# Attention phase: how the per-head `el` score loads are divided between the Sync and Scalar DMA queues

A Trainium2 kernel in raw Bass, reviewed for correctness before it was run.

## The reference

~~~python
import numpy as np
import jax
import jax.numpy as jnp
def _softmax(x, axis=-1):
    return jax.nn.softmax(x, axis=axis)
def _gelu(x):
    return jax.nn.gelu(x, approximate=True)
def _silu(x):
    return jax.nn.silu(x)
def _sigmoid(x):
    return jax.nn.sigmoid(x)
def _layernorm(x, axis=-1, eps=1e-05):
    m = jnp.mean(x, axis=axis, keepdims=True)
    v = jnp.var(x, axis=axis, keepdims=True)
    return (x - m) / jnp.sqrt(v + eps)
def _scatter_add(tgt, idx, src, axis=0):
    return tgt.at[idx].add(src)
def _segment_sum(src, seg, n):
    return jax.ops.segment_sum(src, seg, n)
kernel_name = 'mk_gnn_ffn_d2_gnn_r16_7dde6c'
def setup_inputs(seed: int=0):
    np.random.seed(seed)
    _w = jnp.asarray
    def _rec_inputs():
        import jax
        import jax.numpy as jnp
        _gk = jax.random.key(seed)
        x = -0.0003713 + 1 * jax.random.normal(jax.random.fold_in(_gk, 1), (3125, 256), jnp.float32)
        _s = jax.random.randint(jax.random.fold_in(_gk, 2), (50000,), 0, 3125, jnp.int32)
        _d = jax.random.randint(jax.random.fold_in(_gk, 3), (50000,), 0, 3125, jnp.int32)
        _loop = jnp.arange(3125, dtype=jnp.int32)
        src = jnp.concatenate([_s, _d, _loop])
        dst = jnp.concatenate([_d, _s, _loop])
        _o = jnp.argsort(dst, stable=True)
        src = src[_o]
        dst = dst[_o]
        edge_attr_8 = 0.000735704 + 1.0001 * jax.random.normal(jax.random.fold_in(_gk, 12), (103125, 8), jnp.float32)
        return (x, src, dst, edge_attr_8)
    x, src, dst, edge_attr_8 = _rec_inputs()
    def _L0_gnn_setup():
        import jax, jax.numpy as jnp
        import numpy as np
        from jax.ops import segment_max, segment_sum
        N_NODES = 3125
        N_EDGES = 50000
        IN_CH = 256
        HEADS = 8
        OUT_CH = 32
        NEG_SLOPE = 0.2
        EPS = 1e-16
        key = jax.random.key(seed)
        k1, k2, k3, k4, k5 = jax.random.split(key, 5)
        x = jax.random.normal(k1, (N_NODES, IN_CH), dtype=jnp.float32)
        edge_index = jax.random.randint(k2, (2, N_EDGES), 0, N_NODES, dtype=jnp.int64)
        W = jax.random.normal(k3, (HEADS * OUT_CH, IN_CH), dtype=jnp.float32) * (1.0 / np.sqrt(IN_CH))
        a_left = jax.random.normal(k4, (HEADS, OUT_CH), dtype=jnp.float32) * (1.0 / np.sqrt(OUT_CH))
        a_right = jax.random.normal(k5, (HEADS, OUT_CH), dtype=jnp.float32) * (1.0 / np.sqrt(OUT_CH))
        return {'x': x, 'edge_index': edge_index, 'W': W, 'a_left': a_left, 'a_right': a_right}
    _L0_gnn_all = _L0_gnn_setup()
    _L0_gnn_in = {k: v for k, v in _L0_gnn_all.items() if k in ('W', 'a_left', 'a_right')}
    del _L0_gnn_all
    def _L0_ffn_setup():
        import jax, jax.numpy as jnp
        import numpy as np
        D_MODEL = 256
        N_EXPERTS = 16
        HIDDEN = 512
        SCALE = 0.02
        key = jax.random.key(seed)
        ks = jax.random.split(key, 5)
        x = jax.random.normal(ks[0], (4, 512, D_MODEL), dtype=jnp.float32)
        gate_w = jax.random.normal(ks[1], (D_MODEL, N_EXPERTS), dtype=jnp.float32) * SCALE
        gate_b = jnp.zeros((N_EXPERTS,), dtype=jnp.float32)
        w1 = jax.random.normal(ks[2], (N_EXPERTS, D_MODEL, HIDDEN), dtype=jnp.float32) * SCALE
        w2 = jax.random.normal(ks[3], (N_EXPERTS, D_MODEL, HIDDEN), dtype=jnp.float32) * SCALE
        w3 = jax.random.normal(ks[4], (N_EXPERTS, HIDDEN, D_MODEL), dtype=jnp.float32) * SCALE
        return {'x': x, 'gate_w': gate_w, 'gate_b': gate_b, 'w1': w1, 'w2': w2, 'w3': w3}
    _L0_ffn_all = _L0_ffn_setup()
    _L0_ffn_in = {k: v for k, v in _L0_ffn_all.items() if k in ('gate_w', 'gate_b', 'w1', 'w2', 'w3')}
    del _L0_ffn_all
    def _L1_gnn_setup():
        import jax, jax.numpy as jnp
        import numpy as np
        N = 1250
        E = 20000
        D_IN = 256
        D_H = 256
        D_E = 8
        NEG_SLOPE = 0.2
        def gat_conv(x, src, dst, W, a_src, a_dst, b):
            h = x @ W
            s = h @ a_src
            d = h @ a_dst
            alpha = jax.nn.leaky_relu(s[src] + d[dst], NEG_SLOPE)
            n = h.shape[0]
            m = jax.ops.segment_max(alpha, dst, num_segments=n)
            ex = jnp.exp(alpha - m[dst])
            denom = jax.ops.segment_sum(ex, dst, num_segments=n)
            w = ex / (denom[dst] + 1e-16)
            out = jax.ops.segment_sum(h[src] * w[:, None], dst, num_segments=n)
            return out + b
        key = jax.random.key(seed)
        ks = jax.random.split(key, 12)
        x = jax.random.normal(ks[0], (N, D_IN), jnp.float32)
        edge_index = jax.random.randint(ks[1], (2, E), 0, N, dtype=jnp.int32)
        edge_attr = jax.random.normal(ks[2], (E, D_E), jnp.float32)
        batch = jnp.zeros((N,), jnp.int32)
        def gat_params(k, d_in):
            k1, k2, k3 = jax.random.split(k, 3)
            W = jax.random.normal(k1, (d_in, D_H), jnp.float32) * (1.0 / np.sqrt(d_in))
            a_s = jax.random.normal(k2, (D_H,), jnp.float32) * 0.1
            a_d = jax.random.normal(k3, (D_H,), jnp.float32) * 0.1
            b = jnp.zeros((D_H,), jnp.float32)
            return (W, a_s, a_d, b)
        W1, as1, ad1, b1 = gat_params(ks[3], D_IN)
        W2, as2, ad2, b2 = gat_params(ks[4], D_H)
        W3, as3, ad3, b3 = gat_params(ks[5], D_H)
        return dict(x=x, edge_index=edge_index, edge_attr=edge_attr, batch=batch, W1=W1, as1=as1, ad1=ad1, b1=b1, W2=W2, as2=as2, ad2=ad2, b2=b2, W3=W3, as3=as3, ad3=ad3, b3=b3)
    _L1_gnn_all = _L1_gnn_setup()
    _L1_gnn_in = {k: v for k, v in _L1_gnn_all.items() if k in ('W1', 'as1', 'ad1', 'b1', 'W2', 'as2', 'ad2', 'b2', 'W3', 'as3', 'ad3', 'b3')}
    del _L1_gnn_all
    def _L1_ffn_setup():
        import jax, jax.numpy as jnp
        import numpy as np
        B, S, D = (8, 256, 256)
        H = 4 * D
        CAPACITY = 0.5
        key = jax.random.key(seed)
        ks = jax.random.split(key, 6)
        x = jax.random.normal(ks[0], (B, S, D), dtype=jnp.float32)
        attention_mask = jnp.zeros((B, 1, 1, S), dtype=jnp.float32)
        wr = jax.random.normal(ks[1], (D, 1), dtype=jnp.float32) * 0.02
        br = jnp.zeros((1,), dtype=jnp.float32)
        w1 = jax.random.normal(ks[2], (D, H), dtype=jnp.float32) * 0.02
        b1 = jnp.zeros((H,), dtype=jnp.float32)
        w2 = jax.random.normal(ks[3], (H, D), dtype=jnp.float32) * 0.02
        b2 = jnp.zeros((D,), dtype=jnp.float32)
        return {'x': x, 'attention_mask': attention_mask, 'wr': wr, 'br': br, 'w1': w1, 'b1': b1, 'w2': w2, 'b2': b2}
    _L1_ffn_all = _L1_ffn_setup()
    _L1_ffn_in = {k: v for k, v in _L1_ffn_all.items() if k in ('attention_mask', 'wr', 'br', 'w1', 'b1', 'w2', 'b2')}
    del _L1_ffn_all
    return {'x': x, 'src': src, 'dst': dst, 'edge_attr_8': edge_attr_8, 'L0_gnn_W': _L0_gnn_in['W'], 'L0_gnn_a_left': _L0_gnn_in['a_left'], 'L0_gnn_a_right': _L0_gnn_in['a_right'], 'L0_ffn_gate_w': _L0_ffn_in['gate_w'], 'L0_ffn_gate_b': _L0_ffn_in['gate_b'], 'L0_ffn_w1': _L0_ffn_in['w1'], 'L0_ffn_w2': _L0_ffn_in['w2'], 'L0_ffn_w3': _L0_ffn_in['w3'], 'L1_gnn_W1': _L1_gnn_in['W1'], 'L1_gnn_as1': _L1_gnn_in['as1'], 'L1_gnn_ad1': _L1_gnn_in['ad1'], 'L1_gnn_b1': _L1_gnn_in['b1'], 'L1_gnn_W2': _L1_gnn_in['W2'], 'L1_gnn_as2': _L1_gnn_in['as2'], 'L1_gnn_ad2': _L1_gnn_in['ad2'], 'L1_gnn_b2': _L1_gnn_in['b2'], 'L1_gnn_W3': _L1_gnn_in['W3'], 'L1_gnn_as3': _L1_gnn_in['as3'], 'L1_gnn_ad3': _L1_gnn_in['ad3'], 'L1_gnn_b3': _L1_gnn_in['b3'], 'L1_ffn_attention_mask': _L1_ffn_in['attention_mask'], 'L1_ffn_wr': _L1_ffn_in['wr'], 'L1_ffn_br': _L1_ffn_in['br'], 'L1_ffn_w1': _L1_ffn_in['w1'], 'L1_ffn_b1': _L1_ffn_in['b1'], 'L1_ffn_w2': _L1_ffn_in['w2'], 'L1_ffn_b2': _L1_ffn_in['b2']}
def reference(x, src, dst, edge_attr_8, L0_gnn_W, L0_gnn_a_left, L0_gnn_a_right, L0_ffn_gate_w, L0_ffn_gate_b, L0_ffn_w1, L0_ffn_w2, L0_ffn_w3, L1_gnn_W1, L1_gnn_as1, L1_gnn_ad1, L1_gnn_b1, L1_gnn_W2, L1_gnn_as2, L1_gnn_ad2, L1_gnn_b2, L1_gnn_W3, L1_gnn_as3, L1_gnn_ad3, L1_gnn_b3, L1_ffn_attention_mask, L1_ffn_wr, L1_ffn_br, L1_ffn_w1, L1_ffn_b1, L1_ffn_w2, L1_ffn_b2):
    import jax
    import jax.numpy as jnp
    def _L0_gnn_ref(x, edge_index, W, a_left, a_right):
        import jax, jax.numpy as jnp
        import numpy as np
        from jax.ops import segment_max, segment_sum
        N_NODES = 3125
        N_EDGES = 50000
        IN_CH = 256
        HEADS = 8
        OUT_CH = 32
        NEG_SLOPE = 0.2
        EPS = 1e-16
        N = x.shape[0]
        H, C = (HEADS, OUT_CH)
        loops = jnp.arange(N, dtype=edge_index.dtype)
        src = jnp.concatenate([edge_index[0], loops])
        dst = jnp.concatenate([edge_index[1], loops])
        Wh = (x @ W.T).reshape(N, H, C)
        e_left = jnp.einsum('nhc,hc->nh', Wh, a_left)
        e_right = jnp.einsum('nhc,hc->nh', Wh, a_right)
        e = e_left[src] + e_right[dst]
        e = jnp.where(e >= 0, e, NEG_SLOPE * e)
        e_max = segment_max(e, dst, num_segments=N)
        e_max = jnp.where(jnp.isfinite(e_max), e_max, 0.0)
        e_exp = jnp.exp(e - e_max[dst])
        denom = segment_sum(e_exp, dst, num_segments=N)
        alpha = e_exp / (denom[dst] + EPS)
        out = segment_sum(Wh[src] * alpha[:, :, None], dst, num_segments=N)
        return out.reshape(N, H * C)
    def _L0_ffn_ref(x, gate_w, gate_b, w1, w2, w3):
        import jax, jax.numpy as jnp
        import numpy as np
        D_MODEL = 256
        N_EXPERTS = 16
        HIDDEN = 512
        SCALE = 0.02
        n_experts = w1.shape[0]
        logits = jnp.einsum('bsd,de->bse', x, gate_w) + gate_b
        probs = jax.nn.softmax(logits, axis=-1)
        top_probs, top_idx = jax.lax.top_k(probs, 2)
        top_probs = top_probs / jnp.sum(top_probs, axis=-1, keepdims=True)
        dispatch = jnp.sum(jax.nn.one_hot(top_idx, n_experts, dtype=x.dtype) * top_probs[..., None], axis=-2)
        h1 = jnp.einsum('bsd,edh->bseh', x, w1)
        h2 = jnp.einsum('bsd,edh->bseh', x, w2)
        hidden = jax.nn.silu(h1) * h2
        expert_out = jnp.einsum('bseh,eho->bseo', hidden, w3)
        return jnp.einsum('bseo,bse->bso', expert_out, dispatch)
    def _L1_gnn_ref(x, edge_index, edge_attr, batch, W1, as1, ad1, b1, W2, as2, ad2, b2, W3, as3, ad3, b3):
        import jax, jax.numpy as jnp
        import numpy as np
        N = 1250
        E = 20000
        D_IN = 256
        D_H = 256
        D_E = 8
        NEG_SLOPE = 0.2
        def gat_conv(x, src, dst, W, a_src, a_dst, b):
            h = x @ W
            s = h @ a_src
            d = h @ a_dst
            alpha = jax.nn.leaky_relu(s[src] + d[dst], NEG_SLOPE)
            n = h.shape[0]
            m = jax.ops.segment_max(alpha, dst, num_segments=n)
            ex = jnp.exp(alpha - m[dst])
            denom = jax.ops.segment_sum(ex, dst, num_segments=n)
            w = ex / (denom[dst] + 1e-16)
            out = jax.ops.segment_sum(h[src] * w[:, None], dst, num_segments=n)
            return out + b
        norms = jnp.linalg.norm(x, axis=1, keepdims=True)
        norms = jnp.where(norms == 0, 1e-08, norms)
        x = x / norms
        loop = jnp.arange(N, dtype=edge_index.dtype)
        src = jnp.concatenate([edge_index[0], loop])
        dst = jnp.concatenate([edge_index[1], loop])
        x = jax.nn.gelu(gat_conv(x, src, dst, W1, as1, ad1, b1), approximate=False)
        x = jax.nn.gelu(gat_conv(x, src, dst, W2, as2, ad2, b2), approximate=False)
        x = jax.nn.gelu(gat_conv(x, src, dst, W3, as3, ad3, b3), approximate=False)
        return x
    def _L1_ffn_ref(x, attention_mask, wr, br, w1, b1, w2, b2):
        import jax, jax.numpy as jnp
        import numpy as np
        B, S, D = (8, 256, 256)
        H = 4 * D
        CAPACITY = 0.5
        b, s, d = x.shape
        weights = (jnp.einsum('bsd,do->bso', x, wr) + br)[..., 0]
        k = max(1, int(CAPACITY * s))
        kk = k - 1 if k > 1 else 1
        _, idx = jax.lax.top_k(weights, k)
        sel_idx = idx[:, :kk]
        sel = jnp.take_along_axis(x, sel_idx[:, :, None], axis=1)
        h = jax.nn.gelu(jnp.einsum('bkd,dh->bkh', sel, w1) + b1)
        y = jnp.einsum('bkh,hd->bkd', h, w2) + b2
        w_sel = jnp.take_along_axis(weights, sel_idx, axis=1)
        y = y * w_sel[..., None]
        batch_idx = jnp.arange(b)[:, None]
        processed = jnp.zeros_like(x).at[batch_idx, sel_idx].set(y)
        return processed + x
    edge_index = jnp.stack([src, dst])
    batch0 = jnp.zeros((3125,), jnp.int32)
    x = x + _L0_gnn_ref(_layernorm(x, axis=-1), edge_index, L0_gnn_W, L0_gnn_a_left, L0_gnn_a_right)
    x = x + _L0_ffn_ref(_layernorm(x, axis=-1)[None], L0_ffn_gate_w, L0_ffn_gate_b, L0_ffn_w1, L0_ffn_w2, L0_ffn_w3)[0]
    x = x + _L1_gnn_ref(_layernorm(x, axis=-1), edge_index, edge_attr_8, batch0, L1_gnn_W1, L1_gnn_as1, L1_gnn_ad1, L1_gnn_b1, L1_gnn_W2, L1_gnn_as2, L1_gnn_ad2, L1_gnn_b2, L1_gnn_W3, L1_gnn_as3, L1_gnn_ad3, L1_gnn_b3)
    x = x + _L1_ffn_ref(_layernorm(x, axis=-1)[None], L1_ffn_attention_mask, L1_ffn_wr, L1_ffn_br, L1_ffn_w1, L1_ffn_b1, L1_ffn_w2, L1_ffn_b2)[0]
    return x
_drawn_inputs = setup_inputs
def setup_inputs(seed=0):
    import zlib
    import numpy as np
    out = dict(_drawn_inputs(seed))
    spreads = {'L0_ffn_gate_b': (0.0, 0.754),
     'L1_gnn_b1': (0.0, 0.658),
     'L1_gnn_b2': (0.0, 0.302),
     'L1_gnn_b3': (0.0, 0.1),
     'L1_ffn_b1': (0.0, 0.8),
     'L1_ffn_b2': (0.0, 0.682)}
    factors = {'L0_ffn_gate_w': 3.738,
     'L0_ffn_w1': 3.483,
     'L0_ffn_w2': 3.447,
     'L0_ffn_w3': 3.437,
     'L1_gnn_W1': 8.0,
     'L1_gnn_as1': 8.0,
     'L1_gnn_ad1': 8.0,
     'L1_gnn_W2': 4.389,
     'L1_gnn_as2': 8.0,
     'L1_gnn_ad2': 8.0,
     'L1_gnn_as3': 8.0,
     'L1_gnn_ad3': 8.0,
     'L1_ffn_wr': 3.729,
     'L1_ffn_w1': 4.712,
     'L1_ffn_w2': 4.41}
    for name, (base, spread) in spreads.items():
        noise = np.random.default_rng([zlib.crc32(name.encode()), seed]).standard_normal(out[name].shape)
        drawn = base * np.exp(spread * noise) if base else spread * noise
        out[name] = jnp.asarray(drawn.astype(out[name].dtype))
    for name, factor in factors.items():
        out[name] = (out[name] * factor).astype(out[name].dtype)
    return out
~~~

## The kernel before

This version passed the check below.

Parts that the change does not touch are left out, as marked.

~~~python
import numpy as np
import concourse.bass as bass
from concourse import mybir
from contextlib import ExitStack
F32 = mybir.dt.float32
BF16 = mybir.dt.bfloat16
I32 = mybir.dt.int32
ALU = mybir.AluOpType
ACT = mybir.ActivationFunctionType
AX = mybir.AxisListType
P = 128
N = 3125
D = 256
E = 103125
HEADS, CH = 8, 32
NB = -(-N // P)
NP = NB * P
DL = 16
SA, SC = 8, 392
NS = SA * SC
assert NS >= N and DL * SA == P
WIN = NP // DL
WPB = P // DL
ET = -(-E // P)
EC = -(-ET // P)
GROUP = 6
LOOPS = ET + GROUP
ECOL = LOOPS + NB
SLOPE = 0.2
PAD = 4000.0
BIG = 1024.0
NEG = -1.0e30
WQ, WPQ = 2, WIN // 2
def new_semaphore(nc, g, name):
    s = nc.alloc_semaphore(name)
# ... lines 36 to 44 left out
class Chain:
    def __init__(self, eng, sem, base=0):
        self.eng, self.sem, self.base, self.n = eng, sem, base, 0
    def __call__(self, ins):
        ins.then_inc(self.sem, 1)
        self.n += 1
        return ins
    def wait(self):
        self.eng.wait_ge(self.sem, self.base + self.n)
@phase
def edges_phase(nc, g, src, dst):
    with ExitStack() as ctx:
        sb = lambda n, s, d=F32: ctx.enter_context(nc.sbuf_tensor(n, s, d))
        sem = lambda n: new_semaphore(nc, g, n)
# ... lines 59 to 75 left out
        psT = [ctx.enter_context(nc.psum_tensor(f"psT{i}", [P, 512], F32)) for i in range(2)]
# ... lines 77 to 84 left out
        def _(sp):
# ... lines 86 to 99 left out
            sp.dma_start(tmmB[:, :, :].rearrange("p a b -> p (a b)"),
                         g["mm_dram"].rearrange("a b -> (a b)").rearrange("(o n) -> o n", o=1).broadcast_to([P, 2 * EC * P])).then_inc(s_mmb, 16)
            sp.wait_ge(s_w, 1)
            for k in range(2):
# ... lines 104 to 139 left out
        def _(dve):
# ... lines 141 to 166 left out
            W = slice(0, WPQ)
# ... lines 168 to 207 left out
def adjacency_phase(nc, g):
    with ExitStack() as ctx:
        sb = lambda n, s, d=F32: ctx.enter_context(nc.sbuf_tensor(n, s, d))
        sem = lambda n: new_semaphore(nc, g, n)
        NG = GROUP + 1
        SS, AHEAD = 4, 2
# ... lines 214 to 227 left out
        ps = [ctx.enter_context(nc.psum_tensor(f"cnt{i}", [P, 512], F32)) for i in range(4)]
# ... lines 229 to 234 left out
        view = g["mask_dram"].rearrange("(w l) (a c) -> w (l a) c", l=DL, c=SC)
        load = lambda eng, row, w, most: eng.value_load(wt[0:1, row, bass.ds(w, 1)], min_val=0, max_val=most)
        def blocks(eng, windows):
            with eng.Fori(0, NB) as b:
                most = load(eng, 3, b, ET)
                with eng.If(most > 0):
                    windows(b, True)
                with eng.If(most < 1):
                    windows(b, False)
        @block.vector
# ... lines 245 to 319 left out
        def _(pool):
            nc.gpsimd.memset(wneg[:, 0:1], 0.0).then_inc(s_c, 1)
            def stage(b, j, wait=True):
# ... lines 323 to 331 left out
                pool.wait_ge(s_raw, w + 1)
                nc.gpsimd.tensor_tensor(st[:, s, 0, :], st[:, s, 0, :], wneg[:, s:s + 1].broadcast_to([P, NG]),
                                        ALU.add).then_inc(s_st, 1)
                n = (j + 1) % SS
# ... lines 336 to 359 left out
FULL = N // P
def load_nodes(eng, tile, rows, sem):
    eng.dma_start(tile[:, 0:FULL, :], rows[0:FULL * P, :].rearrange("(b p) f -> p b f", p=P)).then_inc(sem, 16)
    eng.dma_start(tile[0:N - FULL * P, FULL, :], rows[FULL * P:N, :]).then_inc(sem, 16)
def store_nodes(eng, tile, rows, sem):
    eng.dma_start(rows[0:FULL * P, :].rearrange("(b p) f -> p b f", p=P), tile[:, 0:FULL, :]).then_inc(sem, 16)
    eng.dma_start(rows[FULL * P:N, :], tile[0:N - FULL * P, FULL, :]).then_inc(sem, 16)
L1_LOOPS = 1250
@phase
def loops_phase(nc, g):
    M = N - L1_LOOPS
    Q = 15
    assert M % Q == 0 and M // Q <= P
    R = M // Q
    with ExitStack() as ctx:
        sb = lambda n, s, d=F32: ctx.enter_context(nc.sbuf_tensor(f"lp_{n}", s, d))
        sem = lambda n: new_semaphore(nc, g, f"lp_{n}")
# ... lines 377 to 379 left out
        flat = g["mask_dram"].rearrange("a b -> (a b)")
        start = L1_LOOPS * (NS + 1)
        diag = flat[start:start + M * (NS + 1)].rearrange("(r q s) -> r q s", q=Q, s=NS + 1)[:, :, 0:1]
        @block.sync
        def _(sp):
# ... lines 385 to 404 left out
def node_phase(nc, g, name, xt, x_in=None, y=None, y_in=None, x_out=None, unit=False, xn_out=None, layernorm=True):
    with ExitStack() as ctx:
        sb = lambda n, s, d=F32: ctx.enter_context(nc.sbuf_tensor(f"{name}_{n}", s, d))
        sem = lambda n: new_semaphore(nc, g, f"{name}_{n}")
        ps = [ctx.enter_context(nc.psum_tensor(f"{name}_ps{i}", [P, 512], F32)) for i in range(4)]
# ... lines 410 to 460 left out
                                                         scalar=0.0, op0=ALU.mult, op1=ALU.add,
                                                         accum_out=rs[:, 2, b:b + 1]))
                        c.wait()
                    else:
                        i.then_inc(s_n, 1)
                if unit:
                    nc.vector.tensor_scalar(rs[:, 0, :], rs[:, 2, :], 0.0, 1e-8, ALU.is_equal, ALU.mult).then_inc(s_mv, 1)
                    dve.wait_ge(s_sq, 2)
                    dve.wait_ge(s_mv, 2)
                    c(nc.vector.tensor_tensor(rs[:, 1, :], rs[:, 1, :], rs[:, 0, :], ALU.add))
                    c.wait()
                    c(nc.vector.reciprocal(rs[:, 1, :], rs[:, 1, :]))
                    c.wait()
                    for b in range(NB):
                        nc.vector.tensor_scalar(xn[:, b, :], xn[:, b, :], rs[:, 1, b:b + 1], None,
                                                ALU.mult).then_inc(s_n, 1)
            for b in range(NB):
                dve.wait_ge(s_T, b + 1)
                nc.vector.tensor_copy(xt[:, :, b * P:(b + 1) * P],
                                      ps[b % 4][:, 0:2 * P].rearrange("p (k n) -> p k n", k=2)).then_inc(s_xt, 1)
        @block.scalar
        def _(act):
            if layernorm:
                act.wait_ge(s_mv, 1)
                nc.scalar.activation(rs[:, 1, :], rs[:, 0, :], ACT.Sqrt).then_inc(s_sq, 1)
                if unit:
                    act.wait_ge(s_mv, 2)
                    nc.scalar.activation(rs[:, 1, :], rs[:, 2, :], ACT.Sqrt).then_inc(s_sq, 1)
        @block.tensor
        def _(pe):
            for b in range(NB):
                if layernorm:
                    pe.wait_ge(s_n, b + 1)
                if b >= 4:
                    pe.wait_ge(s_xt, b - 3)
                for k in range(2):
                    last = nc.tensor.transpose(ps[b % 4][:, k * P:(k + 1) * P], xn[:, b, k * P:(k + 1) * P],
                                               g["ident"][:, :])
                last.then_inc(s_T, 1)
@phase
def project_phase(nc, g, name, xt, hx, w, a_l, a_r, heads, w_is_out_in):
    R = D + heads
    with ExitStack() as ctx:
        sb = lambda n, s, d=F32: ctx.enter_context(nc.sbuf_tensor(f"{name}_{n}", s, d))
        sem = lambda n: new_semaphore(nc, g, f"{name}_{n}")
        wn = sb("wn", [P, 2, D])
        wT = sb("wT", [P, 2, D])
        A = sb("A", [P, 2, 2 * heads])
        wx = sb("wx", [P, 2, R])
        wl = sb("wl", [P, 2, heads])
        lr = sb("lr", [heads, 2, NP])
        ps = [ctx.enter_context(nc.psum_tensor(f"{name}_ps{i}", [P, 512], F32)) for i in range(4)]
        psl = [ctx.enter_context(nc.psum_tensor(f"{name}_psl{i}", [P, 512], F32)) for i in range(2)]
        s_z, s_a, s_w, s_T, s_Tc, s_A, s_wx, s_h, s_hc, s_l, s_lc, s_st = (
            sem(n) for n in ("s_z", "s_a", "s_w", "s_T", "s_Tc", "s_A", "s_wx", "s_h", "s_hc", "s_l", "s_lc", "s_st"))
        block = ctx.enter_context(nc.Block())
        io, oi = (wT, wn) if w_is_out_in else (wn, wT)
        HC = D // heads
        NL = -(-NP // 512)
        n_a = 2 * 2 * max(1, heads // 2)
        @block.sync
        def _(sp):
            sp.dma_start(wn[:, :, :], w.rearrange("(k p) n -> p k n", p=P)).then_inc(s_w, 16)
            sp.wait_ge(s_z, 1)
            for i, a in enumerate((a_l, a_r)):
                for k in range(2):
                    hh = max(1, heads // 2)
                    for j in range(hh):
                        m = P // hh
                        h = k * hh + j if heads > 1 else 0
                        fl = a if len(a.shape) == 1 else a.rearrange("h c -> (h c)")
                        sp.dma_start(A[j * m:(j + 1) * m, k, i * heads + h:i * heads + h + 1],
                                     fl[k * P + j * m:k * P + (j + 1) * m].rearrange("(p o) -> p o", o=1)).then_inc(s_a, 16)
            sp.wait_ge(s_lc, NL)
            sp.dma_start(g["el_dram"][0:heads, :, :], lr[:, :, :]).then_inc(s_st, 16)
            sp.wait_ge(s_st, 16)
        @block.tensor
        def _(pe):
            pe.wait_ge(s_w, 16)
            for k in range(2):
                for m in range(2):
                    last = nc.tensor.transpose(ps[k][:, m * P:(m + 1) * P], wn[:, m, k * P:(k + 1) * P], g["ident"][:, :])
                last.then_inc(s_T, 1)
            pe.wait_ge(s_Tc, 2)
            pe.wait_ge(s_a, 16 * n_a)
            for k in range(2):
                for m in range(2):
                    last = nc.tensor.matmul(ps[2 + k][:, 0:2 * heads], oi[:, m, k * P:(k + 1) * P], A[:, m, :],
                                            start=m == 0, stop=m == 1)
                last.then_inc(s_A, 1)
            pe.wait_ge(s_wx, 2)
            for q in range(NL):
                n = min(512, NP - q * 512)
                if q >= 2:
                    pe.wait_ge(s_lc, q - 1)
                for k in range(2):
                    last = nc.tensor.matmul(psl[q % 2][0:heads, 0:n], wl[:, k, :], xt[:, k, q * 512:q * 512 + n],
                                            start=k == 0, stop=k == 1)
                last.then_inc(s_l, 1)
            for b in range(NB):
                if b >= 4:
                    pe.wait_ge(s_hc, b - 3)
                for k in range(2):
                    last = nc.tensor.matmul(ps[b % 4][:, 0:R], xt[:, k, b * P:(b + 1) * P], wx[:, k, :],
                                            start=k == 0, stop=k == 1)
                last.then_inc(s_h, 1)
        @block.vector
        def _(dve):
            nc.vector.memset(A[:, :, :], 0.0).then_inc(s_z, 1)
            for k in range(2):
                dve.wait_ge(s_T, k + 1)
                nc.vector.tensor_copy(wT[:, k, :], ps[k][:, 0:D]).then_inc(s_Tc, 1)
            dve.wait_ge(s_Tc, 2)
            for k in range(2):
                dve.wait_ge(s_A, k + 1)
                nc.vector.tensor_copy(wl[:, k, :], ps[2 + k][:, 0:heads])
                nc.vector.tensor_scalar(wx[:, k, D:R], ps[2 + k][:, heads:2 * heads], 1.0 - SLOPE, None, ALU.mult)
                nc.vector.tensor_copy(wx[:, k, 0:D], io[:, k, :]).then_inc(s_wx, 1)
            for b in range(NB):
                dve.wait_ge(s_h, b + 1)
                nc.vector.tensor_copy(hx[:, b, 0:R], ps[b % 4][:, 0:R]).then_inc(s_hc, 1)
        @block.scalar
        def _(act):
            for q in range(NL):
                n = min(512, NP - q * 512)
                act.wait_ge(s_l, q + 1)
                nc.scalar.activation(lr[:, 0, q * 512:q * 512 + n], psl[q % 2][0:heads, 0:n], ACT.Copy, scale=-1.0)
                nc.scalar.activation(lr[:, 1, q * 512:q * 512 + n], psl[q % 2][0:heads, 0:n], ACT.Copy, scale=-SLOPE).then_inc(s_lc, 1)
TG = [7, 6, 6, 6]
T0 = [sum(TG[:i]) for i in range(4)]
CUT = T0[2] * P
assert sum(TG) * P >= NS > (sum(TG) - 1) * P
@phase
def attention_phase(nc, g, name, hx, y, heads, h0, H, body, bias=None, y_dram=None):
    HC = D // heads
    W = H * HC
    assert H == 1 or W == P
    MS = 2 if H > 1 else 3
    assert body % 3 == 0 and body % MS == 0
    with ExitStack() as ctx:
        sb = lambda n, s, d=F32: ctx.enter_context(nc.sbuf_tensor(f"{name}_{n}", s, d))
        sem = lambda n: new_semaphore(nc, g, f"{name}_{n}")
        el = sb("el", [P, H, 2, NS])
        sc = sb("scores", [P, 3, NS])
        mask = sb("mask", [P, MS, NS])
        pT = sb("probsT", [P, 2, 7 * P])
        nm = sb("negmax", [P, 3])
        den = sb("den", [P, 3, H, 2])
        rden = sb("rden", [P, 3, H])
        spare = sb("spare", [1, 1])
        bb = sb("bias", [P, D]) if bias is not None else None
        has = sb("has_edge", [P, NB]) if bias is not None else None
        psT = [ctx.enter_context(nc.psum_tensor(f"{name}_psT{i}", [P, 1024], F32)) for i in range(2)]
        psO = [ctx.enter_context(nc.psum_tensor(f"{name}_psO{i}", [P, 512], F32)) for i in range(3)]
        if H > 1:
            oT = sb("sumsT", [P, P])
            psY = ctx.enter_context(nc.psum_tensor(f"{name}_psY", [P, 512], F32))
        s_oT, s_yT = sem("s_oT"), sem("s_yT")
        names = ("s_leaky", "s_nm", "s_ex", "s_T", "s_ev", "s_mm", "s_sum", "s_rd", "s_has",
                 "s_y", "s_fin", "s_bias")
        s_lk, s_nm, s_ex, s_T, s_ev, s_mm, s_sum, s_rd, s_has, s_y, s_fin, s_bias = (
            sem(n) for n in names)
        s_mask = [sem(f"s_mask{i}") for i in range(body)]
        s_store, s_free = sem("s_store"), sem("s_free")
        s_el = [sem(f"s_el{h}") for h in range(H)]
        block = ctx.enter_context(nc.Block())
        LOOP = (NB - (1 if H > 1 else 2)) // body
        T_CREDIT, EV_CREDIT, MM_CREDIT, Y_CREDIT, NM_CREDIT = 12, 2, 2, 3, MS * H
        halves = (slice(0, CUT), slice(CUT, NS))
        def bodies(eng, emit):
            with eng.Fori(0, LOOP) as i:
                emit(i * body, body, False)
            emit(LOOP * body, NB - LOOP * body, True)
        def col(t, b, c):
            return t[:, bass.ds(b, 1), c:c + 1].rearrange("p o c -> p (o c)")
        @block.sync
        def _(sp):
            for h in range(H):
                sp.dma_start(el[:, h, :, :], g["el_dram"][h0 + h:h0 + h + 1, :, 0:NS].broadcast_to([P, 2, NS])).then_inc(s_el[h], 16)
            if bias is not None:
                sp.dma_start(bb[:, :], bias.rearrange("(o n) -> o n", o=1).broadcast_to([P, D])).then_inc(s_bias, 16)
            def emit(b, n, last):
                for i in range(n):
                    sp.wait_ge(s_nm, (b + i) * H + H)
                    sp.dma_start(mask[:, i % MS, :],
                                 g["mask_dram"][bass.ds((b + i) * P, P), :]).then_inc(s_mask[i % body], 16)
            bodies(sp, emit)
        if y_dram is not None:
            @block.gpsimd
            def _(pool):
                pool.sem_inc(s_free, 3)
                def emit(b, n, last):
                    for i in range(n):
                        pool.wait_ge(s_y, b + (i + 1 + Y_CREDIT))
                        nc.gpsimd.dma_start(y_dram[bass.ds((b + i) * P, P), h0 * HC:h0 * HC + W], y[:, i % 3, :]).then_inc(s_store, 16)
                        pool.wait_ge(s_store, (b + i) * 16 + 16)
                        pool.sem_inc(s_free, 1)
                bodies(pool, emit)
        @block.scalar
        def _(act):
            def exps(b, k, j):
                if j == 0:
                    act.wait_ge(s_nm, b * H + (k + 1 + NM_CREDIT))
                    if k % H == 0:
                        act.wait_ge(s_y, b + (k // H + 1))
                nc.scalar.activation(sc[:, k % 3, halves[j]], sc[:, k % 3, halves[j]], ACT.Exp, scale=-1.0,
                                     bias=nm[:, k % 3:k % 3 + 1], accum_out=den[:, k // H % 3, k % H, j:j + 1]).then_inc(s_ex, 1)
            def copy_out(b, k, gi):
                n = (b * H + k) * 4 + gi
                act.wait_ge(s_T, n + (T_CREDIT + 1))
                act.wait_ge(s_mm, n + (MM_CREDIT - 1))
                w = TG[gi] * P
                nc.scalar.activation(pT[:, gi % 2, 0:w], psT[gi % 2][:, 0:w], ACT.Copy).then_inc(s_ev, 1)
            def emit(b, n, last):
                U = n * H
                for k in range(U):
                    for gi in range(4):
                        copy_out(b, k, gi)
                        if gi % 2 == 1 and (not last or k + 1 < U):
                            exps(b, k + 1, gi // 2)
            exps(0, 0, 0)
            exps(0, 0, 1)
            bodies(act, emit)
            if bias is not None:
                act.wait_ge(s_y, NB + Y_CREDIT)
                nc.scalar.activation(y[:, :, :], y[:, :, :], ACT.Gelu).then_inc(s_fin, 1)
                act.wait_ge(s_fin, 1)
        @block.vector
        def _(dve):
            dve.sem_inc(s_y, Y_CREDIT)
            dve.sem_inc(s_nm, NM_CREDIT)
            if bias is not None:
                dve.wait_ge(s_bias, 16)
            def maxima(b, k):
                u = b * H + k
                c = k % 3
                if k % H == 0:
                    i = k // H
                    dve.wait_ge(s_mask[i % body], (b // body + i // body) * 16 + 16 if isinstance(b, int)
                                else b // body * 16 + (i // body * 16 + 16))
                if isinstance(b, int) and u < H:
                    dve.wait_ge(s_el[u], 16)
                dve.wait_ge(s_T, u * 4 + (T_CREDIT - 8))
                nc.vector.scalar_tensor_tensor(sc[:, c, :], el[:, k % H, 0, :], col(hx, b + k // H, D + h0 + k % H),
                                               el[:, k % H, 1, :], ALU.subtract, ALU.min).then_inc(s_lk, 1)
                dve.wait_ge(s_lk, u + 1)
                nc.vector.memset(spare[:, :], 0.0)
                nc.vector.tensor_tensor_reduce(out=sc[:, c, :], in0=sc[:, c, :], in1=mask[:, k // H % MS, :],
                                               scale=1.0, scalar=3.0e38, op0=ALU.add, op1=ALU.min,
                                               accum_out=nm[:, c:c + 1]).then_inc(s_nm, 1)
                if bias is not None:
                    dve.wait_ge(s_nm, u + (NM_CREDIT + 1))
                    nc.vector.tensor_scalar(has[:, bass.ds(b + k, 1)], nm[:, c:c + 1], -NEG / 2, None, ALU.is_lt)
            def finish(b, k):
                blk = b + k // H
                i = k // H % 3
                dve.wait_ge(s_ex, (b * H + k) * 2 + 2)
                nc.vector.tensor_tensor(rden[:, i, :], den[:, i, :, 0], den[:, i, :, 1], ALU.add).then_inc(s_sum, 1)
                dve.wait_ge(s_sum, blk + 1)
                nc.vector.reciprocal(rden[:, i, :], rden[:, i, :]).then_inc(s_rd, 1)
                dve.wait_ge(s_rd, blk + 1)
                if bias is not None:
                    nc.vector.tensor_tensor(rden[:, i, :], rden[:, i, :], has[:, bass.ds(blk, 1)], ALU.mult).then_inc(s_has, 1)
                    dve.wait_ge(s_has, blk + 1)
                dve.wait_ge(s_mm, (b * H + k) * 4 + (4 + MM_CREDIT))
                if y_dram is not None:
                    dve.wait_ge(s_free, blk + 1)
                if H > 1:
                    nc.vector.tensor_copy(oT[:, :], psO[i][:, 0:P]).then_inc(s_oT, 1)
                    dve.wait_ge(s_yT, blk + 1)
                o = y[:, bass.ds(blk, 1), :] if y_dram is None else y[:, i:i + 1, :]
                if bias is None:
                    nc.vector.tensor_tensor(o.rearrange("p o (h c) -> p (o h) c", h=H),
                                            psY[:, 0:W].rearrange("p (h c) -> p h c", h=H),
                                            rden[:, i, :].rearrange("p (h o) -> p h o", o=1).broadcast_to([P, H, HC]),
                                            ALU.mult).then_inc(s_y, 1)
                else:
                    nc.vector.scalar_tensor_tensor(o.rearrange("p o c -> p (o c)"), psO[i][:, 0:D], rden[:, i, 0:1],
                                                   bb[:, :], ALU.mult, ALU.add).then_inc(s_y, 1)
            def emit(b, n, last):
                U = n * H
                for k in range(U):
                    if not last or k + 2 < U:
                        maxima(b, k + 2)
                    if k % H == H - 1:
                        finish(b, k)
            maxima(0, 0)
            maxima(0, 1)
            bodies(dve, emit)
        @block.tensor
        def _(pe):
            pe.sem_inc(s_T, T_CREDIT)
            pe.sem_inc(s_mm, MM_CREDIT)
            pe.sem_inc(s_ev, EV_CREDIT)
            def transposes(b, n):
                k, gi = n // 4, n % 4
                if gi % 2 == 0:
                    pe.wait_ge(s_ex, (b * H + k) * 2 + (gi // 2 + 1))
                pe.wait_ge(s_ev, b * H * 4 + (n + EV_CREDIT - 1))
                for t in range(TG[gi]):
                    c0 = (T0[gi] + t) * P
                    r = min(P, NS - c0)
                    last = nc.tensor.transpose(psT[gi % 2][0:r, t * P:(t + 1) * P], sc[:, k % 3, c0:c0 + r], g["ident"][:, :])
                last.then_inc(s_T, 1)
            def products(b, n):
                k, gi = n // 4, n % 4
                pe.wait_ge(s_ev, b * H * 4 + (n + EV_CREDIT + 1))
                if gi == 0 and k % H == 0:
                    pe.wait_ge(s_y, b + (k // H + 1))
                h = k % H
                c0 = (h0 + h) * HC
                for t in range(TG[gi]):
                    tt = T0[gi] + t
                    r = min(P, NS - tt * P)
                    probs, feats = pT[0:r, gi % 2, t * P:(t + 1) * P], hx[0:r, tt, c0:c0 + HC]
                    if H > 1:
                        last = nc.tensor.matmul(psO[k // H % 3][h * HC:(h + 1) * HC, 0:P], feats, probs, start=tt == 0, stop=tt == sum(TG) - 1)
                    else:
                        last = nc.tensor.matmul(psO[k % 3][:, 0:D], probs, feats, start=tt == 0, stop=tt == sum(TG) - 1)
                last.then_inc(s_mm, 1)
                if H > 1 and gi == 3 and h == H - 1:
                    pe.wait_ge(s_oT, b + (k // H + 1))
                    nc.tensor.transpose(psY[:, 0:P], oT[:, :], g["ident"][:, :]).then_inc(s_yT, 1)
            def emit(b, n, last):
                G = n * H * 4
                for i in range(G):
                    if not last or i + 1 < G:
                        transposes(b, i + 1)
                    products(b, i)
            transposes(0, 0)
            bodies(pe, emit)
XE, HID = 16, 512
CT = 5
NCH = NB // CT
HALF = CT * P // 2
assert NCH * CT == NB and HALF <= 512
HB = HID // P
EXTRA = N - FULL * P
NT = (2 * N + XE * (P - 1)) // P
assert NT % 2 == 0
NPAIR = NT // 2
@phase
def router_phase(nc, g, xt, xn, slot, gate, tile_e, xs, a):
    with ExitStack() as ctx:
        sb = lambda n, s, d=F32: ctx.enter_context(nc.sbuf_tensor(f"rt_{n}", s, d))
        sem = lambda n: new_semaphore(nc, g, f"rt_{n}")
        gw = sb("gate_w", [P, 2, XE])
        gb = sb("gate_b", [P, XE])
        lg = sb("logits", [P, NB, XE])
        pr = sb("probs", [P, NB, XE])
        red = sb("red", [P, 3, NB])
        top = sb("top", [P, NB, 8])
        idx = sb("idx", [P, NB, 8], mybir.dt.uint32)
        idf = sb("idx_f32", [P, NB, 8])
        io = sb("iota", [P, NB, XE])
        hot = sb("one_hot", [P, 3, NB, XE])
        pos = sb("position", [P, NB, XE])
        pick = sb("picked", [P, NB, XE])
        slf = sb("slot_f32", [P, 2, NB])
        ones = sb("ones", [P, P])
        before = sb("before", [P, P])
        floor = sb("tile_floor", [P, XE, NB])
        full = sb("tile_used", [P, XE, NB])
        tiles = sb("tiles", [P, XE])
        order = sb("expert_order", [P, XE, XE])
        base = sb("base", [P, 3, XE])
        tio = sb("tile_index", [1, NT, XE])
        tef = sb("tile_expert_f32", [1, NT])
        zero = sb("zero", [P, D])
        ps = ctx.enter_context(nc.psum_tensor("rt_ps", [P, 512], F32))
        psw = ctx.enter_context(nc.psum_tensor("rt_ps_within", [P, 512], F32))
        pst = ctx.enter_context(nc.psum_tensor("rt_ps_total", [P, 512], F32))
        s_in, s_io, s_l, s_c, s_z, s_e, s_one, s_hot, s_rank, s_zero, s_clear, s_slot, s_scat = (
            sem(n) for n in ("s_in", "s_io", "s_l", "s_c", "s_z", "s_e", "s_one", "s_hot", "s_rank", "s_zero", "s_clear",
                             "s_slot", "s_scat"))
        block = ctx.enter_context(nc.Block())
        rows = lambda b: P if b < FULL else EXTRA
        @block.sync
        def _(sp):
            sp.dma_start(gw[:, :, :], a["L0_ffn_gate_w"].rearrange("(k p) n -> p k n", p=P)).then_inc(s_in, 16)
            sp.dma_start(gb[:, :], a["L0_ffn_gate_b"].rearrange("(o n) -> o n", o=1).broadcast_to([P, XE])).then_inc(s_in, 16)
            sp.wait_ge(s_zero, 1)
            sp.dma_start(xs.rearrange("(t p) f -> p t f", p=P),
                         zero[:, :].rearrange("p (o f) -> p o f", o=1).broadcast_to([P, NT, D])).then_inc(s_clear, 16)
        @block.gpsimd
        def _(pool):
            iota = lambda out, pattern, base=0: nc.gpsimd.iota(out, pattern, base=base, channel_multiplier=0,
                                                               allow_small_or_imprecise_dtypes=True).then_inc(s_io, 1)
            nc.gpsimd.memset(before[:, :], 1.0).then_inc(s_one, 1)
            iota(io[:, :, :], [[0, NB], [1, XE]])
            iota(floor[:, :, :], [[0, XE], [P, NB]])
            iota(order[:, :, :], [[1, XE], [-1, XE]])
            iota(tio[:, :, :], [[1, NT], [0, XE]])
            pool.wait_ge(s_one, 1)
            nc.gpsimd.affine_select(out=before[:, :], in_=before[:, :], compare_op=ALU.is_gt, fill=0.0, base=0,
                                    pattern=[[1, P]], channel_multiplier=-1).then_inc(s_io, 1)
# ... lines 857 to 885 left out
        def _(dve):
            c = Chain(dve, s_c)
            wide = lambda v: v.rearrange("p (b o) -> p b o", o=1).broadcast_to([P, NB, XE])
            blocks = lambda p: p[:, 0:NB * XE].rearrange("p (b e) -> p b e", b=NB)
            def step(ins):
# ... lines 891 to 896 left out
            step(nc.vector.tensor_tensor(lg[:, :, :], blocks(ps),
                                         gb[:, :].rearrange("p (o e) -> p o e", o=1).broadcast_to([P, NB, XE]), ALU.add))
            step(nc.vector.tensor_reduce(red[:, 0, :], lg[:, :, :], AX.X, ALU.max))
            nc.vector.tensor_tensor(lg[:, :, :], lg[:, :, :], wide(red[:, 0, :]), ALU.subtract).then_inc(s_z, 1)
# ... lines 901 to 924 left out
            for b in range(1, NB + 1):
                out = pos[:, b, :] if b < NB else base[:, 0, :]
                step(nc.vector.tensor_tensor(out, pos[:, b - 1, :], total[:, b - 1, :], ALU.add))
            each = lambda v, n: v.rearrange("p (e o) -> p e o", o=1).broadcast_to([v.shape[0], XE, n])
            row = lambda v, n: v.rearrange("p (o e) -> p o e", o=1).broadcast_to([v.shape[0], n, XE])
            step(nc.vector.tensor_tensor(full[:, :, :], floor[:, :, :], each(base[:, 0, :], NB), ALU.is_lt))
            step(nc.vector.tensor_reduce(tiles[:, :], full[:, :, :], AX.X, ALU.add))
# ... lines 932 to 946 left out
def moe_phase(nc, g, tile_e, xs, ys, a):
    with ExitStack() as ctx:
        sb = lambda n, s, d=F32: ctx.enter_context(nc.sbuf_tensor(f"moe_{n}", s, d))
        sem = lambda n: new_semaphore(nc, g, f"moe_{n}")
# ... lines 951 to 957 left out
        ps1 = ctx.enter_context(nc.psum_tensor("moe_ps_h1", [P, 512], F32))
        ps2 = ctx.enter_context(nc.psum_tensor("moe_ps_h2", [P, 512], F32))
        psT = ctx.enter_context(nc.psum_tensor("moe_ps_hT", [P, 512], F32))
        psx = ctx.enter_context(nc.psum_tensor("moe_ps_xT", [P, 512], F32))
        pso = [ctx.enter_context(nc.psum_tensor(f"moe_o{i}", [P, 512], F32)) for i in range(2)]
# ... lines 963 to 969 left out
        ident = g["ident"]
        def tiles(eng, step):
            step(0, 0)
            step(1, 1)
            with eng.Fori(0, NPAIR - 2) as i:
                step(i * 2 + 2, 0)
                step(i * 2 + 3, 1)
# ... lines 977 to 1103 left out
def combine_phase(nc, g, y, slot, gate, ys):
    PART = 5
    with ExitStack() as ctx:
        sem = lambda n: new_semaphore(nc, g, f"cb_{n}")
        y2 = ctx.enter_context(nc.sbuf_tensor("cb_second", [P, NB, D], F32))
# ... lines 1109 to 1132 left out
MH = 1024
MB = MH // P
KK = N // 2 - 1
assert int(0.5 * N) - 1 == KK
@phase
def mod_phase(nc, g, xt, xn, a, x3, out):
    with ExitStack() as ctx:
        sb = lambda n, s, d=F32: ctx.enter_context(nc.sbuf_tensor(f"mod_{n}", s, d))
        sem = lambda n: new_semaphore(nc, g, f"mod_{n}")
# ... lines 1142 to 1157 left out
        ps1 = [ctx.enter_context(nc.psum_tensor(f"mod_h{i}", [P, 512], F32)) for i in range(4)]
        pso = [ctx.enter_context(nc.psum_tensor(f"mod_o{i}", [P, 512], F32)) for i in range(2)]
        psw = ctx.enter_context(nc.psum_tensor("mod_w", [P, 512], F32))
# ... lines 1161 to 1164 left out
        block = ctx.enter_context(nc.Block())
        line = lambda v, n: v.rearrange("(o n) -> o n", o=1).broadcast_to([P, n])
        @block.sync
        def _(sp):
# ... lines 1169 to 1274 left out
def program(nc, stop, a, out):
    g = {"semaphores": []}
    with ExitStack() as ctx:
        sb = lambda n, s, d=F32: ctx.enter_context(nc.sbuf_tensor(n, s, d))
        dram = lambda n, s: nc.dram_tensor(n, s, F32).ap()
        g["mm_dram"] = dram("mm_dram", [2, EC * P])
        g["win_dram"] = dram("win_dram", [2, WIN])
        g["mask_dram"] = dram("mask_dram", [NP, NS])
        g["el_dram"] = dram("el_dram", [HEADS, 2, NP])
        g["w_dram"] = dram("w_dram", [NP])
        x1 = dram("x1", [N, D])
# ... lines 1286 to 1288 left out
        with ExitStack() as early:
            sbe = lambda n, s, d=F32: early.enter_context(nc.sbuf_tensor(n, s, d))
# ... lines 1291 to 1297 left out
        with ExitStack() as s:
            hx = s.enter_context(nc.sbuf_tensor("hx0", [P, NB, D + HEADS], F32))
            with ExitStack() as s2:
                xt = s2.enter_context(nc.sbuf_tensor("xt0", [P, 2, NP], F32))
                node_phase(nc, g, "n0", xt, x_in=a["x"])
                project_phase(nc, g, "p0", xt, hx, a["L0_gnn_W"], a["L0_gnn_a_left"], a["L0_gnn_a_right"], HEADS, True)
            HG = P // CH
            with nc.sbuf_tensor("y_stage", [P, 3, P], F32) as stage:
                for h0 in range(0, HEADS, HG):
                    attention_phase(nc, g, f"a0{h0}", hx, stage, HEADS, h0, HG, 6, y_dram=y_dram)
        slot = sb("slot", [P, 2, NB], I32)
        gate = sb("gate", [P, 2, NB])
# ... lines 1310 to 1312 left out
        with ExitStack() as s:
            y, xn = (s.enter_context(nc.sbuf_tensor(n, [P, NB, D], F32)) for n in ("y1", "xn1"))
            xt = s.enter_context(nc.sbuf_tensor("xt1", [P, 2, NP], F32))
# ... lines 1316 to 1325 left out
        for l in (1, 2, 3):
            if l > 1:
                node_phase(nc, g, f"n2{l}", xt, y=y, layernorm=False)
            with nc.sbuf_tensor(f"hx{l}", [P, NB, D + 1], F32) as hx:
# ... lines 1330 to 1335 left out
STOP = 0
_INS = ["x", "src", "dst", "L0_gnn_W", "L0_gnn_a_left", "L0_gnn_a_right", "L0_ffn_gate_w", "L0_ffn_gate_b", "L0_ffn_w1",
# ... lines 1338 to 1340 left out
def kernel(**inputs):
# ... lines 1342 to 1345 left out
    for name in _INS:
        a = np.ascontiguousarray(inputs[name])
        arrays[f"in_{name}"] = a
        args[name] = nc.dram_tensor(f"in_{name}", a.shape, mybir.dt.from_np(a.dtype), kind="ExternalInput").ap()
    o = nc.dram_tensor("out_0", (N, D), F32, kind="ExternalOutput").ap()
# ... lines 1351 to 1354 left out
~~~

## The change

Each attention phase broadcasts, per head, two score rows from `el_dram` into `el`, and with four heads all of these loads went out on the Sync queue ahead of the first mask. The change keeps only head 0 on Sync and has the Scalar engine issue heads 1 to H-1 once head 0 has landed. The first mask then no longer queues behind about 9.6 MB of score rows, so the Vector engine can begin its first maxima sooner. Each head keeps its own completion semaphore `s_el[h]`, and single-head phases only gain a wait.

~~~diff
--- before.py
+++ after.py
@@ -632,12 +632,13 @@
                 emit(i * body, body, False)
             emit(LOOP * body, NB - LOOP * body, True)
         def col(t, b, c):
             return t[:, bass.ds(b, 1), c:c + 1].rearrange("p o c -> p (o c)")
+        def load_el(eng, h):
+            eng.dma_start(el[:, h, :, :], g["el_dram"][h0 + h:h0 + h + 1, :, 0:NS].broadcast_to([P, 2, NS])).then_inc(s_el[h], 16)
         @block.sync
         def _(sp):
-            for h in range(H):
-                sp.dma_start(el[:, h, :, :], g["el_dram"][h0 + h:h0 + h + 1, :, 0:NS].broadcast_to([P, 2, NS])).then_inc(s_el[h], 16)
+            load_el(sp, 0)
             if bias is not None:
                 sp.dma_start(bb[:, :], bias.rearrange("(o n) -> o n", o=1).broadcast_to([P, D])).then_inc(s_bias, 16)
             def emit(b, n, last):
                 for i in range(n):
@@ -677,8 +678,11 @@
                     for gi in range(4):
                         copy_out(b, k, gi)
                         if gi % 2 == 1 and (not last or k + 1 < U):
                             exps(b, k + 1, gi // 2)
+            act.wait_ge(s_el[0], 16)
+            for h in range(1, H):
+                load_el(act, h)
             exps(0, 0, 0)
             exps(0, 0, 1)
             bodies(act, emit)
             if bias is not None:
~~~

## The check

The check is the build for the chip, then a run in the instruction-level simulator with its race detector on. The run must end, and the outputs must be finite and agree with the reference within bounds. The ways it can end:

A. it passes
B. a data race: two accesses to the same memory (SBUF, PSUM or DRAM) that nothing orders, a PSUM bank conflict among them
C. a semaphore race: a wait that different increments can meet, or an increment or clear that is not ordered with a wait and can change what the wait sees
D. deadlock or hang: instructions wait on each other for ever, whether the build finds the cycle, the simulator stops, or the run times out
E. NaN or inf turns up in an output or on the way
F. wrong values: finite, but they differ from the reference by more than the check allows
G. a read of memory that was never written or still holds another tile's data, or an access out of bounds
H. the build refuses the kernel: no space, an operand or instruction that the hardware rules do not allow, or a check of the builder such as low-precision accumulation
I. the chip stops the program with an error

## The review, before the run

**`el`, the buffer whose producer moves.** `el` is `[P, H, 2, NS]`, written only by DMA and read only by the Vector engine, in the `scalar_tensor_tensor` of `maxima`. With H = 4, heads 1, 2 and 3 are now written from the Scalar queue. A wait that covers them must therefore be found on the Vector engine.

The only such wait is `if isinstance(b, int) and u < H: dve.wait_ge(s_el[u], 16)`.
- The prologue calls `maxima(0, 0)` and `maxima(0, 1)`, with `b` the int 0, so `s_el[0]` and `s_el[1]` are waited.
- Head 2 is first read by `maxima(b, k + 2)` at k = 0, inside `bodies(dve, emit)`. There `b` is `i * body` with `i` from `eng.Fori(0, LOOP)`, a runtime value, so the test is false.
- Head 3 follows at k = 1, also without a wait.
- The tail has b = 24 (LOOP = 24 // 6 = 4), so u ≥ 96 and the test is false again.

Nobody ever waits on `s_el[2]` or `s_el[3]`.

**What ordered them before.** All four loads preceded the first mask on the Sync queue, and `maxima(0, 0)` waits `s_mask[0]`. The old version passed because a later completion on the same queue stood for the earlier loads. After the change, heads 2 and 3 are on another queue and nothing waited on comes behind them there. `s_el[1]` belongs to the load in front of them. The Trainium skill's DMA page says the reliable ordering is the DMA's own full completion semaphore, so even the old cover was thin.

**Other paths that could order head 2.**
- The `s_T` wait at u = 2 is `2 * 4 + 4 = 12`, which `T_CREDIT` = 12 meets at once.
- At u = 3 the wait is 16, so it needs four transpose groups, hence `exps(0, 0, *)` on Scalar. Those come after the issue of the DMAs, and issue is not completion.
- `s_mask[0]` now covers only head 0.
- There is no barrier at loop entry in the shown code.

**Timing.** One load is 128 × 2 × 3136 × 4 B = 3.2 MB, roughly 9 µs at the HBM rate the skill's DMA page gives. After `s_el[1]`, `maxima(0, 1)` makes two passes over 3136 elements, about 6.5 µs at one element per cycle. The read of head 2 can start while its load is still in flight. The missing order stands whatever the exact times are.

**Deadlock.** `act.wait_ge(s_el[0], 16)` depends on the first Sync instruction, which waits for nothing. Masks 0 and 1 wait `s_nm` for 4 and 8, met by `NM_CREDIT` = 8. `exps(0, 0, 0)` waits for `s_nm` 9, given by `maxima(0, 0)`, which needs only `s_el[0]` and mask 0. No cycle.

**Single-head phases.** `range(1, 1)` is empty. Only head 0 exists, and `maxima(0, 0)` waits `s_el[0]`. Safe.

**Semaphore counts.** Each `s_el[h]` still gets one increment of 16, so no wait can be met by the wrong load. With heads 2 and 3 unwaited, their increments also have no explicit order with any later clear, but the read of `el` comes first.

**Operands and build.** `load_el` uses the same access patterns, and Scalar may issue plain DMAs. Space is unchanged.

**PSUM, masks, `sc`, `nm`, `den`, `pT`.** Their waits and credits are untouched, and the new Scalar instructions come before the first `exps`.

**Numerics.** The arithmetic is unchanged. If the race were not caught, head 2 or 3 of the first block could use stale bytes.

**Least trust.** The wait guarded by `isinstance(b, int) and u < H`: it covers two of four heads. A wait on `s_el[2]` and `s_el[3]` before the Vector loop would close it.

Chances: A 7%, B 82%, C 3%, D 1%, E 2%, F 2%, G 2%, H 1%, I 0%.

Forecast: B.

## The result

The version failed with a data race.

~~~text
RaceCondition: Single-core race (core 0)
READ(a00_el) without proper synchronization with prior op WRITE(a00_el) that updates a00_s_el2 to 16, but this READ only waited on a00_s_el2 >= 0. The prior op is SDMA packets on HWDGE queue of Activation (qActDynamicHW) engines 0,1,2,3,4,5,6,7,8,9,10,11,12,13,14,15 (#1 on engine 0).
Prior Instruction I-3764 : ACT DMACopy out=[dt.float32@a00_el_set+12544:[[25088, 128], [3136, 2], [1, 3136]]] in=[dt.float32@el_dram_set+12800:[[0, 128], [3200, 2], [1, 3136]]] queue=qActDynamicHW mode=Copy oob_is_err=True cce_op=AluOpType.bypass single_packet=False ant_dge_precooked=True  update:S[a00_s_el2]+=16
Current Instruction I-4747 : DVE TensorScalarPtr out=[dt.float32@a00_scores_set+6272:[[9408, 128], [1, 3136]]] in=[dt.float32@a00_el_set+12544:[[25088, 128], [1, 3136]], dt.float32@hx0_set:R[DVE_tmp_4754][[6600, 128], [1, 1]], dt.float32@a00_el_set+15680:[[25088, 128], [1, 3136]]] op0=AluOpType.subtract reverse0=False op1=AluOpType.min reverse1=False apply_transpose=False is_tensor_scalar_addr=False is_scalar_tensor_tensor=True is_tensor_tensor_scan=False negate_second_output=False  update:S[a00_s_leaky]++1
  Fi
~~~

## The repair

A later version passed the same check. Against the failing version:

~~~diff
--- before.py
+++ after.py
@@ -696,20 +696,20 @@
             if bias is not None:
                 dve.wait_ge(s_bias, 16)
             def maxima(b, k):
                 u = b * H + k
                 c = k % 3
                 if k % H == 0:
                     i = k // H
                     dve.wait_ge(s_mask[i % body], (b // body + i // body) * 16 + 16 if isinstance(b, int)
                                 else b // body * 16 + (i // body * 16 + 16))
-                if isinstance(b, int) and u < H:
-                    dve.wait_ge(s_el[u], 16)
+                if k < H:
+                    dve.wait_ge(s_el[k], 16)
                 dve.wait_ge(s_T, u * 4 + (T_CREDIT - 8))
                 nc.vector.scalar_tensor_tensor(sc[:, c, :], el[:, k % H, 0, :], col(hx, b + k // H, D + h0 + k % H),
                                                el[:, k % H, 1, :], ALU.subtract, ALU.min).then_inc(s_lk, 1)
                 dve.wait_ge(s_lk, u + 1)
                 nc.vector.memset(spare[:, :], 0.0)
                 nc.vector.tensor_tensor_reduce(out=sc[:, c, :], in0=sc[:, c, :], in1=mask[:, k // H % MS, :],
                                                scale=1.0, scalar=3.0e38, op0=ALU.add, op1=ALU.min,
                                                accum_out=nm[:, c:c + 1]).then_inc(s_nm, 1)
                 if bias is not None:
~~~

## Why

**The fault.** The change moves the loads of heads 1 to H-1 to another queue, with `for h in range(1, H):` and `load_el(act, h)` on the Scalar engine. It leaves the Vector engine's wait as it was: `if isinstance(b, int) and u < H:` followed by `dve.wait_ge(s_el[u], 16)`.

That guard lets through only the prologue calls `maxima(0, 0)` and `maxima(0, 1)`, so only `s_el[0]` and `s_el[1]` are waited on. Head 2 is first read by `maxima(b, k + 2)` at k = 0 inside `bodies(dve, emit)`. There `b` is `i * body` with `i` from `eng.Fori(0, LOOP)`, which is not an int, so no wait is emitted. In the tail `b` is the int 24, so `u` is at least 96 and the guard fails again.

**The message, by offset.**
- One head of `el` takes 2 × 3136 = 6272 elements, so the write at `a00_el_set+12544` is head 2 (2 × 6272).
- The source `el_dram_set+12800` is 2 × 2 × 3200, also head 2. The write is on `qActDynamicHW`, so it is a `load_el(act, 2)`.
- The read takes 12544 and 15680, the two rows of head 2.
- Its output at `a00_scores_set+6272` is 2 × 3136, so `c` is 2. With `k % 4` = 2, `k` can be 2 or 14 in the body.
- The `hx0` operand has a register offset, which places the read in the `Fori` body, not in the prologue or tail. The k = 2 instance comes first and has the same hole.
- "only waited on a00_s_el2 >= 0" says that Vector had no wait on that semaphore at all.

**Why the old version passed.** All four loads then stood before the first mask on the Sync queue, and `maxima(0, 0)` waits for `s_mask[0]`. That wait most likely stood for heads 2 and 3. The DMA page supports this reading: a semaphore increment lands after every earlier write of the same SDMA engine, and both transfers have 128 as their slowest dimension, so each uses all 16 engines. That the checker reasons this way is inferred.

After the change mask 0 covers only head 0. Scalar issues the others only after `act.wait_ge(s_el[0], 16)`, and `s_el[1]` speaks for the load ahead of head 2. The `s_T` wait for u = 2 is 2 × 4 + 4 = 12, met by `T_CREDIT` = 12.

**The repair.** One condition changes: `if k < H:` with `dve.wait_ge(s_el[k], 16)`. For H = 4 the prologue still waits for heads 0 and 1. The loop body now emits waits for heads 2 and 3 at k = 2 and k = 3, ahead of their first reads.

Later reads follow those waits on the same engine. On later trips, and in the tail, the waits meet a value already reached. For H = 1 only k = 0 qualifies, as before.

This is a cure and not a silencing. Vector waits for the full increment of the very load it reads, and the loads of heads 1 to 3 stay on the Scalar queue. The repair shown touches nothing else.

**Not settled.** The message, as far as it is printed, names head 2 only. Head 3 has the same hole by the code and gets its wait from the same line. Whether the simulated values would have been wrong was not run.

## On a chip

Yes, it could do harm: nothing would stop Vector from reading head 2 or 3 of `el` before its DMA has landed, so early blocks could get scores from stale bytes. This rests on the code and on the Trainium skill's DMA page, by which the ordering a kernel author has is a completion semaphore at its full count; no such wait covers heads 2 and 3. Whether the timing of a real run would hit the window was not run.

## The review in hindsight

The review named the cause and the letter. The deciding step was to take the Vector engine's only wait on `s_el` and evaluate its guard at each call of `maxima`: an int in the prologue, a runtime value in the `Fori` body, and `u ≥ 96` in the tail. From "Nobody ever waits on `s_el[2]` or `s_el[3]`" the message follows, down to head 2 in the loop body. It then closed another possible cover by number, with the `s_T` wait of 12 against the credit of 12.

One remark is loose: "even the old cover was thin" follows the DMA page's advice, but the page also says that the increment lands after every earlier write of that SDMA engine. The head loads and the mask both have a slowest dimension of 128 and so use all 16 engines, so by that page mask 0's full count did speak for the loads queued before it. The cover was implicit and tied to the queue, which is why moving the loads broke it.

## What to carry to other kernels

When a DMA moves to another queue, find every reader and the wait that proves that load landed; a later transfer's semaphore on the old queue may have been standing in for it. Giving each load its own semaphore does not order the read until the reading engine waits on it, or on something that follows such a wait, unless the engine waits for the full count of a later transfer on the same queue that uses the same engines. Check any wait under a Python condition at every call that may or may not emit it: a test such as `isinstance(b, int)` drops the wait inside a runtime loop, where the first read may be.
